# A change to a kernel

A Trainium2 kernel in raw Bass. Each change is traced through the code before it is run; then its result is given, and at the end why.

## The inputs

From the reference program:

~~~python
kernel_name = 'mk_rec_standalone_d1_rec_r8_ec5f32'
_drawn_inputs = setup_inputs
def setup_inputs(seed: int=0):
    np.random.seed(seed)
    _w = jnp.asarray
    def _rec_inputs():
        import jax
        import jax.numpy as jnp
        _rk = jax.random.key(seed)
        r_x0 = jax.random.bernoulli(jax.random.fold_in(_rk, 1), 1e-05, (1024, 12500)).astype(jnp.float32)
        r_x1 = jax.random.bernoulli(jax.random.fold_in(_rk, 2), 2e-05, (1024, 6250)).astype(jnp.float32)
        r_x2 = jax.random.bernoulli(jax.random.fold_in(_rk, 3), 5e-05, (1024, 2500)).astype(jnp.float32)
        r_x3 = jax.random.bernoulli(jax.random.fold_in(_rk, 4), 0.0001, (1024, 1250)).astype(jnp.float32)
        r_x4 = jax.random.bernoulli(jax.random.fold_in(_rk, 5), 0.0002, (1024, 625)).astype(jnp.float32)
        r_x5 = jax.random.bernoulli(jax.random.fold_in(_rk, 6), 0.0005, (1024, 250)).astype(jnp.float32)
        r_x6 = jax.random.bernoulli(jax.random.fold_in(_rk, 7), 0.001, (1024, 1000)).astype(jnp.float32)
        r_x7 = jax.random.bernoulli(jax.random.fold_in(_rk, 8), 0.002, (1024, 500)).astype(jnp.float32)
        r_x8 = jax.random.bernoulli(jax.random.fold_in(_rk, 9), 0.005, (1024, 200)).astype(jnp.float32)
        r_x9 = jax.random.bernoulli(jax.random.fold_in(_rk, 10), 0.01, (1024, 100)).astype(jnp.float32)
        return (r_x0, r_x1, r_x2, r_x3, r_x4, r_x5, r_x6, r_x7, r_x8, r_x9)
    r_x0, r_x1, r_x2, r_x3, r_x4, r_x5, r_x6, r_x7, r_x8, r_x9 = _rec_inputs()
    def _L0_rec_setup():
        import jax, jax.numpy as jnp
        import numpy as np
        VOCABS = [12500, 6250, 2500, 1250, 625, 250, 1000, 500, 200, 100]
        BATCH = 1024
        EMB_DIM = 64
        key = jax.random.key(seed)
        inp = {}
        for i, v in enumerate(VOCABS):
            key, k_idx, k_w = jax.random.split(key, 3)
            idx = jax.random.randint(k_idx, (BATCH,), 0, v)
            inp[f'x{i}'] = jax.nn.one_hot(idx, v, dtype=jnp.float32)
            inp[f'w{i}'] = jax.random.normal(k_w, (v, EMB_DIM), dtype=jnp.float32) * 0.05
        return inp
    _L0_rec_all = _L0_rec_setup()
    _L0_rec_in = {k: v for k, v in _L0_rec_all.items() if k in ('w0', 'w1', 'w2', 'w3', 'w4', 'w5', 'w6', 'w7', 'w8', 'w9')}
    del _L0_rec_all
    return {'r_x0': r_x0, 'r_x1': r_x1, 'r_x2': r_x2, 'r_x3': r_x3, 'r_x4': r_x4, 'r_x5': r_x5, 'r_x6': r_x6, 'r_x7': r_x7, 'r_x8': r_x8, 'r_x9': r_x9, 'L0_rec_w0': _L0_rec_in['w0'], 'L0_rec_w1': _L0_rec_in['w1'], 'L0_rec_w2': _L0_rec_in['w2'], 'L0_rec_w3': _L0_rec_in['w3'], 'L0_rec_w4': _L0_rec_in['w4'], 'L0_rec_w5': _L0_rec_in['w5'], 'L0_rec_w6': _L0_rec_in['w6'], 'L0_rec_w7': _L0_rec_in['w7'], 'L0_rec_w8': _L0_rec_in['w8'], 'L0_rec_w9': _L0_rec_in['w9']}
def setup_inputs(seed=0):
    import zlib
    import numpy as np
    out = dict(_drawn_inputs(seed))
    spreads = {}
    factors = {}
    for name, (base, spread) in spreads.items():
        noise = np.random.default_rng([zlib.crc32(name.encode()), seed]).standard_normal(out[name].shape)
        drawn = base * np.exp(spread * noise) if base else spread * noise
        out[name] = jnp.asarray(drawn.astype(out[name].dtype))
    for name, factor in factors.items():
        out[name] = (out[name] * factor).astype(out[name].dtype)
    return out
~~~

## The kernel

This version passes the check below. Lines that stand in the diff are not repeated here, as marked.

~~~python
from contextlib import ExitStack
import concourse.bass as bass
from concourse import mybir
# ... lines 4 to 10 stand in the diff
P = 128
# ... lines 12 to 44 stand in the diff
        self.slot, self.turn = k % SLOTS, k // SLOTS
        self.tail = tile + n == TILES[table]
# ... lines 47 to 55 stand in the diff
            at += n
        for chunk in self.chunks:
            chunk.group = self
# ... lines 59 to 77 stand in the diff
    x_tail = [x[P * (n - 1):P * (n - 1) + rows] for n, rows, x in zip(TILES, TAIL, xs)]
    w_dram = [w.rearrange("(p t) d -> p (t d)", p=P) for w in ws]
    with ExitStack() as ctx:
        def sb(name, shape, dt):
            return ctx.enter_context(nc.sbuf_tensor(name, shape, dt))
        def sem(name):
# ... lines 84 to 124 stand in the diff
        flag_ready = sem("flag_ready")
        stored = sem("stored")
        gx_landed = sem("gx_landed")
        gw_landed = sem("gw_landed")
        gx_ready = sem("gx_ready")
        g_multiplied = sem("g_multiplied")
        g_added = sem("g_added")
# ... lines 132 to 166 stand in the diff
                at = chunk.tile * BATCH
                sp.dma_start(x_of(chunk),
# ... lines 169 to 186 stand in the diff
            odd = sp.value_load(odd_flag[0:1, 0:1], min_val=0, max_val=FLAG_MAX)
            sp.wait_ge(stored, 16 * (NT + 1))
            with sp.If(odd != 0):
                for t in range(NT):
                    base = sum(TILES[:t])
                    def load_tile(i, rows, x):
                        sp.wait_ge(g_multiplied, base + i + 1)
                        sp.dma_start(in_slot(0, BATCH)[0:rows], x).then_inc(gx_landed, 16)
                        sp.dma_start(g_weights[:, 0, :], w_dram[t][:, bass.ds(i * D, D)]
                                     ).then_inc(gw_landed, 16)
                    if TILES[t] > 1:
                        with sp.Fori(0, TILES[t] - 1) as i:
# ... lines 199 to 214 stand in the diff
                    act.wait_ge(x_multiplied, chunk.k - SETS + 1)
                nc.scalar.activation(
# ... lines 217 to 318 stand in the diff
                for t in range(NT):
                    base = sum(TILES[:t])
                    def multiply_tile(i, rows):
                        pe.wait_ge(gx_landed, 16 * (base + i + 1))
                        pe.wait_ge(gw_landed, 16 * (base + i + 1))
                        pe.wait_ge(gx_ready, 2 * (base + i + 1))
                        for b in range(NB):
                            block_b = slice(b * P, (b + 1) * P)
                            nc.tensor.matmul(sums[:, b, 0:D], in_slot(0, BATCH)[0:rows, block_b],
                                             g_weights[0:rows, 0, :], start=True, stop=True,
                                             skip_group_check=True)
                            last = nc.tensor.matmul(sums[:, b, D:2 * D],
                                                    in_slot(1, BATCH)[0:rows, block_b],
                                                    g_weights[0:rows, 1, :], start=False, stop=True,
                                                    skip_group_check=True)
                        last.then_inc(g_multiplied, 1)
                    if TILES[t] > 1:
                        with pe.Fori(0, TILES[t] - 1) as i:
                            multiply_tile(i, P)
                    multiply_tile(TILES[t] - 1, TAIL[t])
# ... lines 339 to 347 stand in the diff
                    dve.wait_ge(ones_counted, chunk.k - 1)
                nc.vector.tensor_scalar(
# ... lines 350 to 400 stand in the diff
            odd = dve.value_load(odd_flag[0:1, 0:1], min_val=0, max_val=FLAG_MAX)
            with dve.If(odd != 0):
                steps = [0]
                def g_link(ins):
# ... lines 405 to 419 stand in the diff
                        dve.wait_ge(gw_landed, 16 * (base + i + 1))
                        x, w = in_slot(0, BATCH)[0:rows], g_weights[:, 0, :]
                        nc.vector.tensor_tensor(in_slot(1, BATCH)[0:rows], x, x, ALU.mult
                                                ).then_inc(gx_ready, 1)
# ... lines 424 to 438 stand in the diff
    import concourse.bacc as _bacc
    from concourse.bass_utils import run_bass_kernel_spmd as _run
    nc = _bacc.Bacc("TRN2", target_bir_lowering=False, num_devices=1)
    arrays, xs, ws = {}, [], []
    for i, (tiles, rows) in enumerate(zip(TILES, TAIL)):
        x, w = _np.asarray(inputs[f"r_x{i}"]), _np.asarray(inputs[f"L0_rec_w{i}"])
        full = P * (tiles - 1)
        x = _np.pad(x.T, ((0, full + rows - VOCABS[i]), (0, 0)))
        w = _np.pad(w, ((0, full + P - VOCABS[i]), (0, 0)))
        w = _np.concatenate([w[:full].reshape(P, tiles - 1, D), w[full:].reshape(P, 1, D)], 1)
        for name, a, aps in ((f"in_x{i}_dram", x, xs), (f"in_w{i}_dram", w.reshape(P * tiles, D), ws)):
            a = _np.ascontiguousarray(a)
            arrays[name] = a
            aps.append(nc.dram_tensor(name, a.shape, F32, kind="ExternalInput").ap())
    out = nc.dram_tensor("out_0_dram", (NT + 1, P, NB, D), F32, kind="ExternalOutput").ap()
    rec_kernel(nc, xs, ws, out)
    r = _run(nc, [arrays], core_ids=[0])
    got = r.results[0]["out_0_dram"]
    return _np.ascontiguousarray(got.transpose(2, 1, 0, 3).reshape(BATCH, (NT + 1) * D))
~~~

## The check

Each version is built for the chip and then run in the instruction-level simulator with its race detector on. The run must end, and the outputs must be finite and agree with the reference within bounds. A version can fail by a data race, a semaphore race, a deadlock, NaN or inf, wrong values, a read of memory that it has not written, or a refusal by the build. The simulator fills memory that was never written with NaN and refuses most reads of bytes that still belong to an earlier tile.

## Change 1, to the kernel above

~~~diff
--- before.py
+++ after.py
@@ -4,7 +4,7 @@
 ALU = mybir.AluOpType
 ACT = mybir.ActivationFunctionType
 F32 = mybir.dt.float32
-BF16 = mybir.dt.bfloat16
+F32R = mybir.dt.float32r
 U32 = mybir.dt.uint32
 U8 = mybir.dt.uint8
 I32 = mybir.dt.int32
@@ -12,33 +12,34 @@
 D = 64
 BATCH = 1024
 NB = BATCH // P
-PARTS = 6
-PD = PARTS * D
+HALF = BATCH // 2
 VOCABS = [12500, 6250, 2500, 1250, 625, 250, 1000, 500, 200, 100]
 NT = len(VOCABS)
 TILES = [-(-v // P) for v in VOCABS]
 TAIL = [-(-(v - P * (tiles - 1)) // 16) * 16 for v, tiles in zip(VOCABS, TILES)]
 FULL = [2, 2, 2, 2]
-ROUNDS = [
-    [(8, [[1, 1]]), (6, [[2, 2, 2, 1, 1]]), (4, [[2, 2, 1]]), (9, [[1]]), (5, [[1, 1]])],
-    [(3, [[2, 2, 2], [2, 1, 1]])],
-    [(2, [FULL, [2, 2, 2], [2, 2, 1, 1]])],
-    [(1, [FULL] * 6 + [[1]])],
-    [(0, [FULL] * 12 + [[1, 1]])],
-    [(7, [[2, 1, 1]])],
+ORDER = [
+    (8, [[1, 1]]),
+    (9, [[1]]),
+    (5, [[1, 1]]),
+    (4, [[2, 2, 1]]),
+    (7, [[2, 1, 1]]),
+    (3, [[2, 2, 2], [2, 1, 1]]),
+    (2, [FULL, [2, 2, 2], [2, 2, 1, 1]]),
+    (1, [FULL] * 6 + [[1]]),
+    (0, [FULL] * 12 + [[1, 1]]),
+    (6, [[2, 2, 2, 1, 1]]),
 ]
-LAST_ROUND = len(ROUNDS) - 1
-ORDER = [t for one in ROUNDS for t, _ in one]
-LAST = ORDER[-1]
-FIRSTS = len(ROUNDS[0])
-Q_PLACE = FIRSTS + 1
-PLACE = {t: n + 1 + (n >= FIRSTS) for n, t in enumerate(ORDER)}
+LAST = ORDER[-1][0]
 CHUNK = max(FULL)
 GROUP = sum(FULL)
 SLOTS = 8
-BUFFERS = 4
-LEAD = 2
-SETS = 6
+SETS = 5
+WHOLES = 3
+PAIRS = 4
+AHEAD = 3
+COPY_AFTER, TURN_AFTER, ADD_AFTER = 2, 3, 5
+PROBE = 1.0 + 2.0 ** -20
 class Chunk:
     def __init__(self, k, table, tile, n, at):
         self.k, self.table, self.tile, self.n, self.at = k, table, tile, n, at
@@ -47,9 +48,9 @@
         self.rows = TAIL[table] if self.tail else P
         self.group = None
 class Group:
-    def __init__(self, g, round_, table, tile, sizes, k):
-        self.g, self.round, self.table, self.tile = g, round_, table, tile
-        self.tiles, self.buffer, self.turn = sum(sizes), g % BUFFERS, g // BUFFERS
+    def __init__(self, g, place, table, tile, sizes, k):
+        self.g, self.place, self.table, self.tile = g, place, table, tile
+        self.tiles, self.whole, self.turn, self.pair = sum(sizes), g % WHOLES, g // WHOLES, g % PAIRS
         self.chunks, at = [], 0
         for n in sizes:
             self.chunks.append(Chunk(k + len(self.chunks), table, tile + at, n, at))
@@ -59,19 +60,21 @@
         self.end = k + len(sizes)
 def plan():
     groups, k = [], 0
-    for n, one in enumerate(ROUNDS):
-        for table, lists in one:
-            tile = 0
-            for sizes in lists:
-                groups.append(Group(len(groups), n, table, tile, sizes, k))
-                k, tile = groups[-1].end, tile + sum(sizes)
-            assert tile == TILES[table] and lists[-1][-1] == 1
+    for n, (table, lists) in enumerate(ORDER):
+        tile = 0
+        for sizes in lists:
+            groups.append(Group(len(groups), n, table, tile, sizes, k))
+            k, tile = groups[-1].end, tile + sum(sizes)
+        assert tile == TILES[table] and lists[-1][-1] == 1
     return groups
 GROUPS = plan()
 CHUNKS = [chunk for group in GROUPS for chunk in group.chunks]
 NGROUPS, NCHUNKS = len(GROUPS), len(CHUNKS)
-BEGINS = [min(c.k for g in GROUPS if g.round == n for c in g.chunks) for n in range(len(ROUNDS))] + [NCHUNKS]
+BEGIN = [min(g.chunks[0].k for g in GROUPS if g.place == n) for n in range(NT)]
+END = [max(g.end for g in GROUPS if g.place == n) for n in range(NT)]
 FLAG_MAX = P * NCHUNKS * CHUNK * BATCH
+def due(k, after):
+    return [n for n in range(NT - 1) if min(END[n] - 1 + after, NCHUNKS - 1) == k]
 def rec_kernel(nc, xs, ws, out):
     x_dram = [x[0:P * (n - 1)].rearrange("(p t) b -> p (t b)", p=P) if n > 1 else None
               for n, x in zip(TILES, xs)]
@@ -84,41 +87,41 @@
             return ctx.enter_context(nc.semaphore(name))
         sums = ctx.enter_context(nc.psum_tensor("sums", [P, NB, 512], F32))
         x_ring = sb("x_ring", [P, SLOTS * CHUNK * BATCH], F32)
-        pieces = [sb(f"pieces{i}", [P, 3, 2, GROUP, D], F32) for i in range(BUFFERS)]
+        is_set = [sb(f"is_set{i}", [P, CHUNK * BATCH], F32R) for i in range(SETS)]
         is_one = [sb(f"is_one{i}", [P, CHUNK * BATCH], U8) for i in range(2)]
-        is_set = [sb(f"is_set{i}", [P, CHUNK * BATCH], BF16) for i in range(SETS)]
         one_counts = sb("one_counts", [P, NCHUNKS], F32)
         set_counts = sb("set_counts", [P, NCHUNKS], F32)
-        odd_counts = sb("odd_counts", [P, NCHUNKS], F32)
+        odd_counts = sb("odd_counts", [P, NCHUNKS + 1], F32)
         odd_total = sb("odd_total", [P, 1], F32)
         odd_flag = sb("odd_flag", [1, 1], I32)
-        ones = sb("ones", [P, 1], F32)
-        stages = [sb(f"stage{i}", [P, NB, PD], F32) for i in range(2)]
-        low_sum = sb("low_sum", [P, NB, D], F32)
-        q_low = sb("q_low", [P, NB, D], F32)
-        q_round = sb("q_round", [P, NB, D], F32)
-        emb_sum = sb("emb_sum", [P, NB, D], F32)
-        results = sb("results", [P, NT + 2, NB, D], F32)
-        q_total = results[:, Q_PLACE, :, :]
+        ones = sb("ones", [P, P], F32)
+        identity = sb("identity", [P, P], F32)
+        probe = sb("probe", [P, 1], F32)
+        probe_high = sb("probe_high", [P, 1], F32R)
+        whole = [sb(f"whole{i}", [P, 2, GROUP, D], F32) for i in range(WHOLES)]
+        high = [sb(f"high{i}", [P, GROUP, 2 * D], F32R) for i in range(PAIRS)]
+        low = [sb(f"low{i}", [P, GROUP, 2 * D], F32R) for i in range(PAIRS)]
+        turned = [sb(f"turned{i}", [P, BATCH], F32) for i in range(2)]
+        total = sb("total", [P, NB, 2, D], F32)
+        results = sb("results", [P, NT + 1, NB, D], F32)
         g_weights = sb("g_weights", [P, 2, D], F32)
-        w_landed = [sem(f"w_landed{i}") for i in range(BUFFERS)]
+        w_landed = [sem(f"w_landed{i}") for i in range(WHOLES)]
         x_landed = [sem(f"x_landed{s}") for s in range(SLOTS)]
         x_multiplied = sem("x_multiplied")
         ones_counted = sem("ones_counted")
         set_counted = sem("set_counted")
         squared = sem("squared")
-        rest_ready = sem("rest_ready")
-        pieces_ready = sem("pieces_ready")
+        high_ready = sem("high_ready")
+        probe_ready = sem("probe_ready")
+        parts_ready = sem("parts_ready")
         constants = sem("constants")
-        bank_summed = sem("bank_summed")
-        bank_copied = sem("bank_copied")
-        combined = sem("combined")
-        q_combined = sem("q_combined")
+        unit_ready = sem("unit_ready")
+        sums_copied = sem("sums_copied")
+        sums_turned = sem("sums_turned")
+        emb_copied = sem("emb_copied")
         added = sem("added")
-        q_added = sem("q_added")
-        half_read = sem("half_read")
+        squared_sum = sem("squared_sum")
         fm_ready = sem("fm_ready")
-        last_emb = sem("last_emb")
         odd_compared = sem("odd_compared")
         odd_ready = sem("odd_ready")
         odd_summed = sem("odd_summed")
@@ -132,35 +135,22 @@
         g_chain = sem("g_chain")
         g_done = sem("g_done")
         block = ctx.enter_context(nc.Block())
-        lower, upper = slice(0, NB // 2), slice(NB // 2, NB)
         def in_slot(slot, elements):
             at = slot * CHUNK * BATCH
             return x_ring[:, at:at + elements]
         def x_of(chunk):
             return in_slot(chunk.slot, chunk.n * BATCH)[0:chunk.rows]
-        def piece(group, kind):
-            return pieces[group.buffer][:, kind, :, 0:group.tiles, :]
-        def piece_upper(group, kind):
-            return pieces[group.buffer][:, kind].bitcast(BF16).rearrange(
-                "p m t (d h) -> p m t d h", h=2)[:, :, 0:group.tiles, :, 1]
-        def tile_parts(chunk, t):
-            return pieces[chunk.group.buffer][0:chunk.rows, :, :, chunk.at + t].bitcast(BF16).rearrange(
-                "p k m (d h) -> p k m d h", h=2)[:, :, :, :, 1]
-        def wait_bank(eng, n, b):
-            if b < NB - 1:
-                eng.wait_ge(bank_summed, (NB - 1) * n + b + 1)
-            else:
-                eng.wait_ge(x_multiplied, BEGINS[n + 1])
+        def part_of(group, part):
+            return part[group.pair][:, 0:group.tiles, :].rearrange("p t (m d) -> p m t d", m=2)
+        def summing(n, half):
+            return 2 * (n % 2) + half
+        def turning(n):
+            at = 4 + 2 * (n % 2)
+            return sums[:, at:at + 2, :].rearrange("p a (b m d) -> p (a b) m d", m=2, d=D)
+        halves = (slice(0, NB // 2), slice(NB // 2, NB))
         @block.sync
         def _(sp):
-            def load_w(group):
-                if group.g >= BUFFERS:
-                    sp.wait_ge(x_multiplied, GROUPS[group.g - BUFFERS].end)
-                at = group.tile * D
-                sp.dma_start(pieces[group.buffer][:, 0, 0, 0:group.tiles, :],
-                             w_dram[group.table][:, at:at + group.tiles * D]
-                             ).then_inc(w_landed[group.buffer], 16)
-            def load_x(chunk):
+            for chunk in CHUNKS:
                 if chunk.k >= SLOTS:
                     sp.wait_ge(ones_counted, chunk.k - SLOTS + 1)
                     sp.wait_ge(set_counted, chunk.k - SLOTS + 1)
@@ -169,18 +159,9 @@
                              x_tail[chunk.table] if chunk.tail else
                              x_dram[chunk.table][:, at:at + chunk.n * BATCH]
                              ).then_inc(x_landed[chunk.slot], 16)
-            load_w(GROUPS[0])
-            for group in GROUPS:
-                for chunk in group.chunks:
-                    load_x(chunk)
-                    if chunk.at == 0:
-                        for ahead in range(1 if not group.g else LEAD, LEAD + 1):
-                            if group.g + ahead < NGROUPS:
-                                load_w(GROUPS[group.g + ahead])
-            for n, one in enumerate(ROUNDS[:-1]):
-                sp.wait_ge(added, n + 1)
-                for t, _ in one:
-                    sp.dma_start(out[t + 1], results[:, PLACE[t], :, :]).then_inc(stored, 16)
+            for n, (t, _) in enumerate(ORDER[:-1]):
+                sp.wait_ge(emb_copied, n + 1)
+                sp.dma_start(out[t + 1], results[:, t + 1, :, :]).then_inc(stored, 16)
             sp.wait_ge(fm_ready, 1)
             sp.dma_start(out[0], results[:, 0, :, :]).then_inc(stored, 16)
             sp.wait_ge(flag_ready, 1)
@@ -199,16 +180,22 @@
                             load_tile(i, P, x_dram[t][:, bass.ds(i * BATCH, BATCH)])
                     load_tile(TILES[t] - 1, TAIL[t], x_tail[t])
                 sp.wait_ge(g_done, 1)
-                sp.dma_start(out[0], results[:, 0, :, :]).then_inc(stored, 16)
-                for t in range(NT):
-                    sp.dma_start(out[t + 1], results[:, PLACE[t], :, :]).then_inc(stored, 16)
+                for n in range(NT + 1):
+                    sp.dma_start(out[n], results[:, n, :, :]).then_inc(stored, 16)
                 sp.wait_ge(stored, 2 * 16 * (NT + 1))
         @block.scalar
         def _(act):
+            def load_w(group):
+                if group.g >= WHOLES:
+                    act.wait_ge(parts_ready, group.g - WHOLES + 1)
+                at = group.tile * D
+                act.dma_start(whole[group.whole][:, 0, 0:group.tiles, :],
+                              w_dram[group.table][:, at:at + group.tiles * D]
+                              ).then_inc(w_landed[group.whole], 16)
             def square(group):
-                act.wait_ge(w_landed[group.buffer], 16 * (group.turn + 1))
-                whole = pieces[group.buffer][:, 0, :, 0:group.tiles, :]
-                nc.scalar.activation(whole[:, 1], whole[:, 0], ACT.Square).then_inc(squared, 1)
+                act.wait_ge(w_landed[group.whole], 16 * (group.turn + 1))
+                w = whole[group.whole][:, :, 0:group.tiles, :]
+                nc.scalar.activation(w[:, 1], w[:, 0], ACT.Square).then_inc(squared, 1)
             def count_set(chunk):
                 act.wait_ge(x_landed[chunk.slot], 16 * (chunk.turn + 1))
                 if chunk.k >= SETS:
@@ -217,102 +204,109 @@
                     is_set[chunk.k % SETS][0:chunk.rows, 0:chunk.n * BATCH],
                     x_of(chunk).bitcast(U32), ACT.Sign,
                     accum_out=set_counts[0:chunk.rows, chunk.k:chunk.k + 1]).then_inc(set_counted, 1)
-            def copy_out(n):
-                if n >= 3:
-                    act.wait_ge(added, n - 1)
-                    act.wait_ge(q_added, n - 2)
-                for b in range(NB):
-                    wait_bank(act, n, b)
-                    if n == 0:
-                        bank = sums[:, b, 0:(FIRSTS + 1) * D].rearrange("p (r d) -> p r d", d=D)
-                        nc.scalar.activation(results[:, 1:Q_PLACE + 1, b, :], bank, ACT.Copy
-                                             ).then_inc(bank_copied, 1)
-                    else:
-                        nc.scalar.activation(stages[n % 2][:, b, :], sums[:, b, 0:PD], ACT.Copy
-                                             ).then_inc(bank_copied, 1)
-            act.wait_ge(constants, 3)
-            for group in GROUPS[:LEAD]:
+            def copy_sums(n):
+                act.wait_ge(x_multiplied, END[n])
+                if n >= 2:
+                    act.wait_ge(sums_turned, n - 1)
+                at = summing(n, 0)
+                nc.scalar.activation(turned[n % 2][:, :].rearrange("p (a b) -> p a b", a=2),
+                                     sums[:, at:at + 2, :], ACT.Copy).then_inc(sums_copied, 1)
+            def copy_emb(n, t):
+                act.wait_ge(sums_turned, n + 1)
+                nc.scalar.activation(results[:, t + 1, :, :], turning(n)[:, :, 0, :], ACT.Copy
+                                     ).then_inc(emb_copied, 1)
+            for group in GROUPS[:AHEAD]:
+                load_w(group)
+            act.wait_ge(constants, 4)
+            for group in GROUPS[:AHEAD - 1]:
                 square(group)
             for group in GROUPS:
                 for c, chunk in enumerate(group.chunks):
                     count_set(chunk)
-                    if c == min(2, len(group.chunks) - 1) and group.g + LEAD < NGROUPS:
-                        square(GROUPS[group.g + LEAD])
-                    if chunk.k in BEGINS[1:-1]:
-                        copy_out(BEGINS.index(chunk.k) - 1)
-            for step, banks in enumerate((lower, upper)):
-                act.wait_ge(half_read, step + 1)
-                nc.scalar.activation(results[:, PLACE[LAST], banks, :], sums[:, banks, 0:D], ACT.Copy
-                                     ).then_inc(last_emb, 1)
-            act.wait_ge(last_emb, 2)
-            act.dma_start(out[LAST + 1], results[:, PLACE[LAST], :, :]).then_inc(stored, 16)
+                    if c == min(1, len(group.chunks) - 1):
+                        if group.g + AHEAD < NGROUPS:
+                            load_w(GROUPS[group.g + AHEAD])
+                    if c == min(2, len(group.chunks) - 1) and group.g + AHEAD - 1 < NGROUPS:
+                        square(GROUPS[group.g + AHEAD - 1])
+                    for n in due(chunk.k, COPY_AFTER):
+                        copy_sums(n)
+                    for n in due(chunk.k, ADD_AFTER):
+                        copy_emb(n, ORDER[n][0])
+            n = NT - 1
+            act.wait_ge(x_multiplied, END[n])
+            act.wait_ge(sums_turned, n - 1)
+            for half in range(2):
+                nc.scalar.activation(turned[n % 2][:, half * HALF:(half + 1) * HALF],
+                                     sums[:, summing(n, half), :], ACT.Copy).then_inc(sums_copied, 1)
+            for half, blocks in enumerate(halves):
+                act.wait_ge(sums_turned, n + half + 1)
+                nc.scalar.activation(results[:, LAST + 1, blocks, :], turning(n)[:, blocks, 0, :],
+                                     ACT.Copy).then_inc(emb_copied, 1)
+            act.wait_ge(emb_copied, NT + 1)
+            act.dma_start(out[LAST + 1], results[:, LAST + 1, :, :]).then_inc(stored, 16)
             act.wait_ge(odd_summed, 1)
-            nc.scalar.activation(odd_flag[0:1, 0:1], sums[0:1, NB - 1, 0:1], ACT.Copy
+            nc.scalar.activation(odd_flag[0:1, 0:1], sums[0:1, summing(NT - 2, 0), 0:1], ACT.Copy
                                  ).then_inc(flag_ready, 1)
         @block.gpsimd
         def _(pool):
-            def split(group):
-                pool.wait_ge(squared, group.g + 1)
-                nc.gpsimd.tensor_tensor(piece(group, 1), piece(group, 0), piece_upper(group, 0),
-                                        ALU.subtract).then_inc(rest_ready, 1)
-                pool.wait_ge(rest_ready, group.g + 1)
-                nc.gpsimd.tensor_tensor(piece(group, 2), piece(group, 1), piece_upper(group, 1),
-                                        ALU.subtract).then_inc(pieces_ready, 1)
-            def add_squares(n):
-                stage = stages[n % 2]
-                pool.wait_ge(bank_copied, NB * (n + 1))
-                nc.gpsimd.tensor_tensor(q_low[:, :, :], stage[:, :, 3 * D:4 * D],
-                                        stage[:, :, 5 * D:], ALU.add).then_inc(q_combined, 1)
-                pool.wait_ge(q_combined, 2 * n - 1)
-                nc.gpsimd.tensor_tensor(q_round[:, :, :], q_low[:, :, :], stage[:, :, D:2 * D],
-                                        ALU.add).then_inc(q_combined, 1)
-                pool.wait_ge(q_combined, 2 * n)
-                nc.gpsimd.tensor_tensor(q_total, q_total, q_round[:, :, :], ALU.add
-                                        ).then_inc(q_added, 1)
-                pool.wait_ge(q_added, n)
-            begun = {g.round: g.g for g in reversed(GROUPS)}
+            pool.wait_ge(constants, 4)
+            nc.gpsimd.affine_select(identity[:, :], ones[:, :], [[-1, P]], ALU.is_equal, 0.0, base=0,
+                                    channel_multiplier=1).then_inc(unit_ready, 1)
+            nc.gpsimd.tensor_copy(probe_high[:, :], probe[:, :]).then_inc(probe_ready, 1)
             for group in GROUPS:
-                split(group)
-                for n in range(1, LAST_ROUND):
-                    if group.g == min(begun[n + 1] + LEAD, NGROUPS - 1):
-                        add_squares(n)
+                g = group.g
+                w, upper = whole[group.whole][:, :, 0:group.tiles, :], part_of(group, high)
+                pool.wait_ge(squared, g + 1)
+                if g >= PAIRS:
+                    pool.wait_ge(x_multiplied, GROUPS[g - PAIRS].end)
+                nc.gpsimd.tensor_copy(upper, w).then_inc(high_ready, 1)
+                pool.wait_ge(high_ready, g + 1)
+                nc.gpsimd.tensor_tensor(part_of(group, low), w, upper.bitcast(F32),
+                                        ALU.subtract).then_inc(parts_ready, 1)
         @block.tensor
         def _(pe):
-            places = {t: (i, len(one)) for n, one in enumerate(ROUNDS) for i, (t, _) in enumerate(one)
-                      if n in (0, LAST_ROUND)}
-            def products(chunk, b, t, first):
-                at = t * BATCH + b * P
-                x = is_set[chunk.k % SETS][0:chunk.rows, at:at + P]
-                parts = tile_parts(chunk, t)
-                if chunk.table not in places:
-                    return nc.tensor.matmul(sums[:, b, 0:PD], x, parts, start=first, stop=False,
-                                            skip_group_check=True)
-                at, q_at = places[chunk.table]
-                columns = sums[:, b, :].rearrange("p (r d) -> p r d", d=D)
-                for kind in (2, 1, 0):
-                    last = nc.tensor.matmul(columns[:, at:q_at + 1:q_at - at, :], x, parts[:, kind],
-                                            start=first and kind == 2, stop=False,
-                                            skip_group_check=True)
-                return last
-            pe.wait_ge(constants, 3)
+            def multiply(chunk):
+                group, n = chunk.group, chunk.group.place
+                pe.wait_ge(set_counted, chunk.k + 1)
+                if chunk.k == BEGIN[n] and n >= 2:
+                    pe.wait_ge(sums_copied, n - 1)
+                x = is_set[chunk.k % SETS]
+                for t in range(chunk.n):
+                    for part in (low, high):
+                        w = part[group.pair][0:chunk.rows, chunk.at + t, :]
+                        first = chunk.k == BEGIN[n] and t == 0 and part is low
+                        for half in range(2):
+                            at = t * BATCH + half * HALF
+                            last = nc.tensor.matmul(sums[:, summing(n, half), :], w,
+                                                    x[0:chunk.rows, at:at + HALF], start=first,
+                                                    stop=False, skip_group_check=True)
+                last.then_inc(x_multiplied, 1)
+            def turn(n, blocks):
+                for b in range(blocks.start, blocks.stop):
+                    last = nc.tensor.transpose(turning(n)[:, b, :, :],
+                                               turned[n % 2][:, b * P:(b + 1) * P], identity[:, :])
+                last.then_inc(sums_turned, 1)
+            pe.wait_ge(constants, 4)
+            pe.wait_ge(unit_ready, 1)
             for group in GROUPS:
-                pe.wait_ge(pieces_ready, group.g + 1)
-                n = group.round
+                pe.wait_ge(parts_ready, group.g + 1)
                 for chunk in group.chunks:
-                    pe.wait_ge(set_counted, chunk.k + 1)
-                    first = chunk.k == BEGINS[n]
-                    for b in range(NB):
-                        if first and n:
-                            pe.wait_ge(bank_copied, NB * (n - 1) + b + 1)
-                        for t in range(chunk.n):
-                            last = products(chunk, b, t, first and t == 0)
-                        if chunk.k == BEGINS[n + 1] - 1 and b < NB - 1:
-                            last.then_inc(bank_summed, 1)
-                    last.then_inc(x_multiplied, 1)
-            pe.wait_ge(last_emb, 2)
+                    multiply(chunk)
+                    for n in due(chunk.k, TURN_AFTER):
+                        pe.wait_ge(sums_copied, n + 1)
+                        if n >= 2:
+                            pe.wait_ge(emb_copied, n - 1)
+                            pe.wait_ge(added, n - 1)
+                        turn(n, slice(0, NB))
+            n = NT - 1
+            pe.wait_ge(emb_copied, n - 1)
+            pe.wait_ge(added, n - 1)
+            for half, blocks in enumerate(halves):
+                pe.wait_ge(sums_copied, n + half + 1)
+                turn(n, blocks)
             pe.wait_ge(odd_ready, 1)
-            nc.tensor.matmul(sums[0:1, NB - 1, 0:1], odd_total[:, :], ones[:, :], start=True,
-                             stop=True, skip_group_check=True).then_inc(odd_summed, 1)
+            nc.tensor.matmul(sums[0:1, summing(NT - 2, 0), 0:1], odd_total[:, :], ones[:, 0:1],
+                             start=True, stop=True, skip_group_check=True).then_inc(odd_summed, 1)
             pe.wait_ge(flag_ready, 1)
             odd = pe.value_load(odd_flag[0:1, 0:1], min_val=0, max_val=FLAG_MAX)
             with pe.If(odd != 0):
@@ -339,9 +333,10 @@
         @block.vector
         def _(dve):
             nc.vector.memset(ones[:, :], 1.0).then_inc(constants, 1)
+            nc.vector.memset(probe[:, :], PROBE).then_inc(constants, 1)
             nc.vector.memset(one_counts[:, :], 0.0).then_inc(constants, 1)
             nc.vector.memset(set_counts[:, :], 0.0).then_inc(constants, 1)
-            dve.wait_ge(constants, 3)
+            dve.wait_ge(constants, 4)
             def count_ones(chunk):
                 dve.wait_ge(x_landed[chunk.slot], 16 * (chunk.turn + 1))
                 if chunk.k >= 2:
@@ -350,51 +345,39 @@
                     is_one[chunk.k % 2][0:chunk.rows, 0:chunk.n * BATCH], x_of(chunk), 1.0, None,
                     ALU.is_equal, ALU.add,
                     accum_out=one_counts[0:chunk.rows, chunk.k:chunk.k + 1]).then_inc(ones_counted, 1)
-            def combine(n):
-                dve.wait_ge(bank_copied, NB * (n + 1))
-                if n == 0:
-                    nc.vector.tensor_reduce(
-                        emb_sum[:, :, :],
-                        results[:, 1:FIRSTS + 1, :, :].rearrange("p t b d -> p b d t"),
-                        mybir.AxisListType.X, ALU.add).then_inc(added, 1)
+            def add(n):
+                dve.wait_ge(sums_turned, n + 1)
+                if not n:
+                    nc.vector.tensor_copy(total[:, :, :, :], turning(n)).then_inc(added, 1)
                     return
-                emb, stage = results[:, PLACE[ROUNDS[n][0][0]], :, :], stages[n % 2]
-                nc.vector.tensor_tensor(low_sum[:, :, :], stage[:, :, 2 * D:3 * D],
-                                        stage[:, :, 4 * D:5 * D], ALU.add).then_inc(combined, 1)
-                dve.wait_ge(combined, 2 * n - 1)
-                nc.vector.tensor_tensor(emb, low_sum[:, :, :], stage[:, :, 0:D], ALU.add
-                                        ).then_inc(combined, 1)
-                dve.wait_ge(combined, 2 * n)
-                nc.vector.tensor_tensor(emb_sum[:, :, :], emb_sum[:, :, :], emb, ALU.add
+                dve.wait_ge(added, n)
+                nc.vector.tensor_tensor(total[:, :, :, :], turning(n), total[:, :, :, :], ALU.add
                                         ).then_inc(added, 1)
-            combine_at = {min(BEGINS[n + 1] + SLOTS, NCHUNKS - 1): [] for n in range(LAST_ROUND)}
-            for n in range(LAST_ROUND):
-                combine_at[min(BEGINS[n + 1] + SLOTS, NCHUNKS - 1)].append(n)
             for chunk in CHUNKS:
                 count_ones(chunk)
-                for n in combine_at.get(chunk.k, []):
-                    combine(n)
+                for n in due(chunk.k, ADD_AFTER):
+                    add(n)
             dve.wait_ge(ones_counted, NCHUNKS)
             dve.wait_ge(set_counted, NCHUNKS)
-            nc.vector.tensor_tensor(odd_counts[:, :], set_counts[:, :], one_counts[:, :], ALU.subtract
-                                    ).then_inc(odd_compared, 1)
-            dve.wait_ge(odd_compared, 1)
+            nc.vector.tensor_tensor(odd_counts[:, 0:NCHUNKS], set_counts[:, :], one_counts[:, :],
+                                    ALU.subtract).then_inc(odd_compared, 1)
+            dve.wait_ge(probe_ready, 1)
+            nc.vector.tensor_scalar(odd_counts[:, NCHUNKS:], probe_high[:, :].bitcast(F32), 1.0, None,
+                                    ALU.not_equal).then_inc(odd_compared, 1)
+            dve.wait_ge(odd_compared, 2)
             nc.vector.tensor_reduce(odd_total[:, :], odd_counts[:, :], mybir.AxisListType.X,
                                     ALU.add).then_inc(odd_ready, 1)
-            dve.wait_ge(added, LAST_ROUND)
-            dve.wait_ge(q_added, LAST_ROUND - 1)
-            for banks in (lower, upper):
-                wait_bank(dve, LAST_ROUND, banks.stop - 1)
-                nc.vector.tensor_tensor(emb_sum[:, banks, :], sums[:, banks, 0:D],
-                                        emb_sum[:, banks, :], ALU.add)
-                nc.vector.tensor_tensor(q_total[:, banks, :], sums[:, banks, D:2 * D],
-                                        q_total[:, banks, :], ALU.add).then_inc(half_read, 1)
-            dve.wait_ge(half_read, 2)
-            fm = results[:, 0, :, :]
-            nc.vector.scalar_tensor_tensor(out=fm, in0=emb_sum[:, :, :], scalar=0.5,
-                                           in1=emb_sum[:, :, :], op0=ALU.mult, op1=ALU.mult
-                                           ).then_inc(combined, 1)
-            dve.wait_ge(combined, 2 * (LAST_ROUND - 1) + 1)
+            n = NT - 1
+            emb_sum, q_total, fm = total[:, :, 0, :], total[:, :, 1, :], results[:, 0, :, :]
+            dve.wait_ge(added, n)
+            for half, blocks in enumerate(halves):
+                dve.wait_ge(sums_turned, n + half + 1)
+                nc.vector.tensor_tensor(total[:, blocks, :, :], turning(n)[:, blocks, :, :],
+                                        total[:, blocks, :, :], ALU.add).then_inc(added, 1)
+            dve.wait_ge(added, NT + 1)
+            nc.vector.scalar_tensor_tensor(out=fm, in0=emb_sum, scalar=0.5, in1=emb_sum, op0=ALU.mult,
+                                           op1=ALU.mult).then_inc(squared_sum, 1)
+            dve.wait_ge(squared_sum, 1)
             nc.vector.scalar_tensor_tensor(out=fm, in0=q_total, scalar=-0.5, in1=fm,
                                            op0=ALU.mult, op1=ALU.add).then_inc(fm_ready, 1)
             dve.wait_ge(flag_ready, 1)
@@ -405,15 +388,13 @@
                     ins.then_inc(g_chain, 1)
                     steps[0] += 1
                     dve.wait_ge(g_chain, steps[0])
-                q = q_total
                 dve.wait_ge(stored, 16 * (NT + 1))
                 dve.wait_ge(x_multiplied, NCHUNKS)
                 nc.vector.nop().then_inc(g_multiplied, 1)
-                g_link(nc.vector.memset(q, 0.0))
-                g_link(nc.vector.memset(emb_sum[:, :, :], 0.0))
+                g_link(nc.vector.memset(total[:, :, :, :], 0.0))
                 for t in range(NT):
                     base = sum(TILES[:t])
-                    emb = results[:, PLACE[t], :, :]
+                    emb = results[:, t + 1, :, :]
                     g_link(nc.vector.memset(emb, 0.0))
                     def add_tile(i, rows):
                         dve.wait_ge(gx_landed, 16 * (base + i + 1))
@@ -424,15 +405,16 @@
                         nc.vector.tensor_tensor(g_weights[:, 1, :], w, w, ALU.mult).then_inc(gx_ready, 1)
                         dve.wait_ge(g_multiplied, base + i + 2)
                         nc.vector.tensor_tensor(emb, emb, sums[:, :, 0:D], ALU.add)
-                        nc.vector.tensor_tensor(q, q, sums[:, :, D:2 * D], ALU.add).then_inc(g_added, 1)
+                        nc.vector.tensor_tensor(q_total, q_total, sums[:, :, D:2 * D], ALU.add
+                                                ).then_inc(g_added, 1)
                         dve.wait_ge(g_added, base + i + 1)
                     if TILES[t] > 1:
                         with dve.Fori(0, TILES[t] - 1) as i:
                             add_tile(i, P)
                     add_tile(TILES[t] - 1, TAIL[t])
-                    g_link(nc.vector.tensor_tensor(emb_sum[:, :, :], emb_sum[:, :, :], emb, ALU.add))
-                g_link(nc.vector.tensor_tensor(fm, emb_sum[:, :, :], emb_sum[:, :, :], ALU.mult))
-                g_link(nc.vector.tensor_tensor(fm, fm, q, ALU.subtract))
+                    g_link(nc.vector.tensor_tensor(emb_sum, emb_sum, emb, ALU.add))
+                g_link(nc.vector.tensor_tensor(fm, emb_sum, emb_sum, ALU.mult))
+                g_link(nc.vector.tensor_tensor(fm, fm, q_total, ALU.subtract))
                 nc.vector.tensor_scalar(fm, fm, 0.5, None, ALU.mult).then_inc(g_done, 1)
 def kernel(**inputs):
     import numpy as _np
~~~

### Trace

1. Hunks in order.
   - Constants: BF16 becomes F32R. `ROUNDS` becomes `ORDER`, one table per place. SETS goes from 6 to 5, and WHOLES=3, PAIRS=4, AHEAD=3 and PROBE are new.
   - `plan`, `BEGIN`, `END`, `due`: chunk bookkeeping per table.
   - Buffers: `pieces` and `stages` go. `whole`, `high`, `low`, `turned`, `total`, `identity` and `probe` come in. Semaphores are renamed.
   - Helpers: `summing` uses banks 0-3 and `turning` uses banks 4-7. `wait_bank` goes.
   - SP: outside the fallback it loads only x, and its stores of the tables follow `emb_copied`.
   - ACT: issues weight loads, squares, `copy_sums`, `copy_emb`.
   - Pool: builds the identity and splits the weights. Its squares addition is removed.
   - PE: weights are stationary, x is moving, then transposes.
   - DVE: `add` from PSUM, the probe test, the final sums. `half_read` is removed. The fallback uses `total`.

2. Chunk numbers. Sizes per place are 2,1,2,3,3,6,11,25,50,5, so NCHUNKS=108 and END=2,3,5,8,11,17,28,53,103,108. BEGIN is the shifted list: 0,2,3,5,8,11,17,28,53,103.

3. SBUF. `x_ring` is 65536 bytes, `is_set` 40960, `is_one` 4096, `whole` 12288, `high` and `low` 32768, `turned` 8192, `total` 4096, `results` 22528. With the small tensors this is about 193 KB, below the roughly 208 KiB (212992 bytes) usable. Space closes with room.

4. Weight ring. `act.wait_ge(parts_ready, group.g - WHOLES + 1)`: group 3 waits for 1, the completion of group 0's subtraction, and the copy was already waited through `high_ready`. Group 3 is loaded at group 0's chunk 1, by which time squares 0 and 1 have been issued. Pool needs `squared` 1 and nothing later from ACT, so there is no cycle. Pool at g=4 waits `x_multiplied` for GROUPS[0].end before it rewrites pair 0. PE waits `parts_ready` g+1. The single-chunk group 1 has c=0 for both load and square, and square(3) uses the load issued in group 0. Closed.

5. Does PE read `high` or `is_set` before they are written? `multiply` waits `set_counted` k+1, and ACT waits `x_multiplied` k-4 before reusing one of five sets. Chunk 5 waits for 1. A tail uses `chunk.rows` in both operands. Every tile of the group is written by Pool. Closed.

6. Matmul shapes. Stationary is [rows,128], moving [rows,512], output [128,512] in one bank, with both operands F32R. Two halves go to two banks, so each `start=True` clears only its own bank, on the first low product. High then accumulates, and two parts recover the weight to near fp32. If F32R does not shorten the probe, the odd flag is nonzero and the fp32 fallback recomputes everything, so values are guarded. The Trainium skill does not say how many bits F32R keeps.

7. Transposes. `turning(n)` views 2x512 as 8 blocks of 2x64. Block b has 128 fp32 columns, four to a bank. Input is fp32 [128,128] and the identity is fp32 from `affine_select`, keeping p-j==0. `unit_ready` is waited on by PE. Closed as far as the printed lines go.

8. Progress at the first tables. n=0: copy after chunk 3, turn after chunk 4, emb and add after chunk 6. n=2 begins at chunk 3 and waits `sums_copied` 1; ACT issues that copy at chunk 3, needing only `x_multiplied` 2. turn(2), after chunk 7, needs `emb_copied` 1 and `added` 1, both issued at chunk 6. ACT at chunk 6 runs copy_sums(2), needing `x_multiplied` 5 and `sums_turned` 1; both come from earlier PE work. No cycle.

9. Middle and tail. n=8 has END 103: copy at 104, turn at 105, add at 107. n=9 begins at 103 and waits `sums_copied` 8, met by table 7. Tail: `sums_copied` goes 9 to 10 and 11, `sums_turned` likewise, and the waits are n+half+1 = 10 and 11. `emb_copied` and `added` reach 11 = NT+1. Counts agree.

10. Flag bank. It goes to `summing(8,0)`, bank 0, last read by copy_sums(8), covered by `sums_copied` 10. `odd_compared` reaches 2 before the reduce. Closed.

11. What order stood in the removed tail? DVE read `sums[:, banks, 0:D]`, incremented `half_read`, and only then ACT did `act.wait_ge(half_read, step + 1)` and read the same banks. Those waits are gone. New readers of `turning(n)` are ACT, `act.wait_ge(sums_turned, n + 1)` then a Copy of `turning(n)[:, :, 0, :]`, and DVE, `dve.wait_ge(sums_turned, n + 1)` then `turning(n)`. Is any wait between them?
    - n=0: both wait for 1. ACT increments `emb_copied`, which only SP and PE wait on outside ACT's own tail. DVE increments `added`, which only PE and DVE wait on. Both read banks 4 and 5 on all 128 partitions.
    - n=5: both wait for 6, banks 6 and 7. The next `turn` waits for both readers, but that does not order them against each other.
    - n=9, first half: both wait for 10 and read bank 6.

12. Does a pair of reads matter? The PSUM page of the Trainium skill says two engines on one bank and quadrant at once raise a collision, and names a ScalarE read with a VectorE read among the measured cases, with wrong data returned. Both reads are released by one increment, and each is placed after chunk END+4 in its own stream. For n=9 both engines may already sit at the wait, so overlap is likely. Nothing closes this.

13. Writes against these reads: PE's turn(n+2) waits `emb_copied` and `added`. For n=9 PE writes bank 7 while bank 6 is read. Only the read pair stays open.

14. Fallback: `total` is cleared after `stored` and `x_multiplied`; results likewise. It closes.

15. Ranking: semaphore counts, slot reuse, space and progress close. The one open fault is the unordered ACT and DVE access to one PSUM bank, for every table. The forecast is a bank conflict; the remaining doubt is whether the detector counts two reads.

Verdict before the run: it fails with a data race (chance of passing: 42 in 100).

### Result

The version failed with a data race.

~~~text
PsumBankConflict: PSUM bank conflict (core 0): Activation READ(sums) and the earlier DVE READ(sums) both use PSUM bank 4, partitions 0-31, and nothing orders them: the earlier instruction is DVE instruction #12 and engine Activation is only synchronized with DVE instructions through #4.
Prior Instruction I-2813 : DVE TensorCopy wait:S[sums_turned]>=1 out=[dt.float32@total_set:[[1024, 128], [1, 1024]]] in=[dt.float32@sums_set+2048:[[4096, 128], [1, 1024]]]  update:S[added]++1
Current Instruction I-645 : ACT Activation wait:S[sums_turned]>=1 out=[dt.float32@results_set+4608:[[5632, 128], [1, 512]]] in=[dt.float32@sums_set+2048:[[4096, 128], [128, 8], [1, 64]], 0, 1, 0] func=ActivationFunctionType.Copy  update:S[emb_copied]++1
~~~

## Trying a fix

Steps 11 and 12 found it: for table 0 of `ORDER`, ACT I-645 and DVE I-2813 both wait only for `sums_turned` 1 and read bank 4. A repair must order each ACT copy after DVE's read; the tail halves of n=9 need the same.

~~~diff
--- before.py
+++ after.py
@@ -213,4 +213,5 @@
                                      sums[:, at:at + 2, :], ACT.Copy).then_inc(sums_copied, 1)
             def copy_emb(n, t):
+                act.wait_ge(added, n + 1)
                 act.wait_ge(sums_turned, n + 1)
                 nc.scalar.activation(results[:, t + 1, :, :], turning(n)[:, :, 0, :], ACT.Copy
@@ -241,4 +242,5 @@
             for half, blocks in enumerate(halves):
                 act.wait_ge(sums_turned, n + half + 1)
+                act.wait_ge(added, n + half + 1)
                 nc.scalar.activation(results[:, LAST + 1, blocks, :], turning(n)[:, blocks, 0, :],
                                      ACT.Copy).then_inc(emb_copied, 1)
~~~

Each `added` increment follows DVE's read, so ACT then reads alone; `turn(n)` still waits for both readers before rewriting the banks. Tail counts 10 and 11 match `added`. DVE's additions need only PE turns fed by ACT copies issued earlier, so no cycle appears. Space is unchanged. The remaining risk is a fault the first message hid, such as the float32r products' accuracy or the first run of the tail under the detector. Chance of passing: 85 in 100.

The patched version passed the check.

The run confirms that ordering each ACT copy after DVE's read clears the conflict, though not on a chip; it tested neither hunk alone. The patch cures the fault and gives up the overlap of both reads of one bank. "Table 0 of `ORDER`" is wrong: it is place 0, table 8. "Must order each ACT copy after DVE's read" is too strict: the rule asks only that the two reads of a bank be ordered, so DVE's read could also wait for ACT's copy. "ACT then reads alone" holds per bank: in the tail DVE may read bank 7 while ACT reads bank 6.

## Why change 1 failed

The rule that decides the case is on the PSUM page of the Trainium skill: two engines may not use one bank and quadrant at once, reads included. In the kernel before the change, ACT alone read PSUM in the earlier rounds and DVE took SBUF copies behind `bank_copied`; in the last round ACT waited for `half_read`. That page's measurements say a chip is harmed when the reads overlap: an error and mostly wrong data.

The trace in hindsight. The forecast was right, by the right cause; steps 11 and 12 decided it. Step 9 slips: it says "met by table 7", but `sums_copied` 8 is met by the copy for place 7, which is table 1 in `ORDER`. The chunk counts, `END` values, buffer bytes and tail semaphore values recount correctly. In step 11 "the next `turn`" holds only for the next one into the same banks, `turn(n+2)`, as step 13 has it. The first result settles the doubt in step 15: the detector does count two reads. The trace named no second fault, and the patched version showed none.

To carry over. When a change makes ScalarE and VectorE both read one PSUM bank in the same quadrant, look for waits, direct or through another engine, that put one read after the other's completion; a shared wait on the TensorE producer orders neither read against the other.
